# A change to a kernel

A Trainium2 kernel in raw Bass. Each change is traced through the code before it is run; then its result is given, and at the end why.

## The kernel

This version passes the check below. Parts that the changes do not touch are left out, as marked.

~~~python
from contextlib import ExitStack
import concourse.bass as bass
from concourse import mybir
ALU = mybir.AluOpType
# ... lines 5 to 11 stand in the diff
DH = 64
TOPK = 2
class Group:
    def __init__(self, reg, off=0):
        self.reg, self.off = reg, off
    def __add__(self, n):
        return Group(self.reg, self.off + n)
    def count(self, per, k):
        fixed = self.off * per + k
        return fixed if self.reg is None else self.reg * per + fixed
    def index(self):
        return self.count(1, 0)
def wait(eng, sem, g, per, k):
    v = g.count(per, k)
    if not isinstance(v, int) or v > 0:
        eng.wait_ge(sem, v)
def wait_apart(eng, sem, g, per, k, passed):
    wait(eng, sem, g, per, k)
    eng.sem_inc(passed, 1)
def audio_tower_kernel(nc, x, gamma, beta, tok_w, tok_b, w_qkv, w_out, b_out, sh_gate, sh_up, sh_down,
                       rt_gate, rt_up, rt_down, router_w, routing_bias, out):
    B, N, D = x.shape
    KEEP = int(N * 0.7)
    GB = 4
    NG = B // GB
    TOK = GB * KEEP
    NT = 3
    TT = TOK // NT
    D1 = 128
    D2 = D - D1
    INNER = HEADS * DH
    E = rt_gate.shape[0]
    NE = E + 1
    I = sh_gate.shape[1]
    IC = I // 128
    HC = NE * IC
    QK = 2 * INNER // 128
    OC = INNER // 128
    HU = 4
    UNITS = GB * HEADS // HU
# ... lines 52 to 62 stand in the diff
             if b * KEEP < (t + 1) * TT and (b + 1) * KEEP > t * TT]
    NP = len(PAIRS)
    with ExitStack() as ctx:
        def sb(name, shape, dt=F32):
            return ctx.enter_context(nc.sbuf_tensor(name, shape, dt))
        def sem(name):
            return ctx.enter_context(nc.semaphore(name))
        w_hi = sb("w_hi", [128, 2, WC], F32R)
        w_lo = sb("w_lo", [128, 2, WC], F32R)
        w_down = sb("w_down", [128, NE, IC, D])
        w_o = sb("w_o", [128, OC, D])
        w_router = sb("w_router", [128, E, D])
        ident = sb("ident", [128, 128])
# ... lines 76 to 83 stand in the diff
        neg_half = sb("neg_half", [128, GB])
        eps = sb("eps", [128, GB])
        xt = sb("xt", [N, GB, D])
        xc = sb("xc", [N, GB, D])
        bst = sb("bst", [N, GB, 6])
        mv = sb("mv", [N, GB, 2])
        rstd = sb("rstd", [N, GB])
        neg_mean = sb("neg_mean", [N, GB])
# ... lines 92 to 98 stand in the diff
        acc = sb("acc", [TT, NT, D])
        xn = sb("xn", [TT, NT, D])
        xs = sb("xs", [TT, NT, 3 * 128], F32R)
# ... lines 102 to 104 left out
        xT = sb("xT", [128, 3, TOK], F32R)
        yT = sb("yT", [128, 3, TOK], F32R)
        qk = sb("qk", [128, QK, TOK])
        oT = qk[:, 0:OC, :]
        v1 = sb("v1", [KEEP, GB, HEADS, VW])
        def pairs_of(u):
            return [divmod(HU * (u // 2) + i, PH) for i in range(HU)]
        p = sb("p", [KEEP, 2, HU, KEEP])
# ... lines 113 to 123 stand in the diff
        pr = sb("pr", [TT, NT, E])
        cmp = sb("cmp", [TT, NT, 6])
        keep = sb("keep", [TT, NT, E])
        den = sb("den", [TT, NT, 2])
        rden = sb("rden", [TT, NT])
        cw = sb("cw", [TT, NT, E])
        ps = ctx.enter_context(nc.psum_tensor("ps", [128, 8, 512], F32))
        GU0 = 4
# ... lines 132 to 144 stand in the diff
            return ps[0:parts, k, 0:cols]
        DVE_OUT = [n for n in range(NPR) if n % 4 == 3]
        ACT_OUT = [n for n in range(NPR) if n % 4 != 3]
        def copied(eng, g, n):
            d, a = sum(m <= n for m in DVE_OUT), sum(m <= n for m in ACT_OUT)
            wait(eng, S["prj_a"], g, len(ACT_OUT), a)
            wait(eng, S["prj_d"], g, len(DVE_OUT), d)
        TERMS = [("lo", 0, 0), ("hi", 0, 2), ("lo", 1, 1), ("hi", 1, 1), ("hi", 0, 0)]
        half = {"hi": w_hi, "lo": w_lo}
        CS = 4 * NT
        block = ctx.enter_context(nc.Block())
# ... lines 156 to 162 stand in the diff
                sp.dma_start(xt[:, :, :], src.rearrange("b n d -> n b d")).then_inc(S["ld_x"], 16)
            def load_piece(k):
                if k >= 2:
                    if k - 2 < NPQ:
                        sp.wait_ge(S["w_los_d"], k - 1)
# ... lines 168 to 174 stand in the diff
                    parts = [(gt, 0, I), (up, I, 2 * I)]
                for w, a, b in parts:
                    sp.dma_start(stage[:, k % 2, 0, a:b], w[0:D1, :]).then_inc(S[f"ld_w{k % 2}"], 16)
# ... lines 178 to 197 stand in the diff
                load_piece(k)
            sp.dma_start(w_o[:, :, :], w_out.rearrange("(c p) d -> p c d", p=128)).then_inc(S["ld_small"], 16)
            sp.dma_start(w_down[:, 0, :, :], sh_down.rearrange("(c p) d -> p c d", p=128)).then_inc(S["ld_small"], 16)
# ... lines 201 to 216 stand in the diff
            step(Group(None, NG - 2), True, True, False)
            step(Group(None, NG - 1), True, False, False)
            store(Group(None, NG - 1))
            sp.wait_ge(S["st_out"], 16 * NG)
        @block.tensor
        def _(pe):
            mm = nc.tensor.matmul
            def rank_rows(g):
                wait(pe, S["f_score"], g, 1, 1)
                wait(pe, S["xev_d"], g + -1, 1, 1)
                for b in range(GB):
# ... lines 228 to 247 stand in the diff
                        last = mm(ps[:, banks[k], t * TT:(t + 1) * TT], xs[:, t, 128 * k:128 * (k + 1)].bitcast(F32),
                                  ident[0:TT, 0:TT], start=True, stop=True, is_transpose=True)
                    last.then_inc(done, 1)
# ... lines 251 to 257 stand in the diff
                wait(pe, S["xev_d"], g, 1, 1)
                for n in range(NPR):
                    bk = GU0 + n % 4
                    if n < 4:
                        wait(pe, S["comb"], g + -2, CS, CS)
                    else:
                        m = n - 4
                        if m in DVE_OUT:
# ... lines 266 to 297 stand in the diff
                    wait(pe, S["ssub"], g, UNITS, u - 1)
                r = DH * (u % 2)
                for i, (b, c) in enumerate(pairs_of(u)):
                    last = mm(ps[0:KEEP, u % 2, i * KEEP:(i + 1) * KEEP], qk[r:r + DH, c, KEEP * b:KEEP * (b + 1)],
                              qk[r:r + DH, QK // 2 + c, KEEP * b:KEEP * (b + 1)], start=True, stop=True)
                last.then_inc(S["s_pe"], 1)
            def transpose_p(g, u):
                wait(pe, S["sexp"], g, UNITS, u + 1)
                if u > 0:
                    wait(pe, S["pte"], g, UNITS, u)
                for k in range(HU):
                    last = mm(ps[0:KEEP, 2, k * KEEP:(k + 1) * KEEP], p[:, u % 2, k, :], ident[0:KEEP, 0:KEEP],
                              start=True, stop=True, is_transpose=True)
                last.then_inc(S["t_pe"], 1)
# ... lines 312 to 320 stand in the diff
                    last = mm(ps[0:KEEP, 3, i * VW:(i + 1) * VW], pT[:, u % 2, i, :], v1[:, b, 2 * c + u % 2, :],
                              start=True, stop=True)
                last.then_inc(S["pv_pe"], 1)
            def gate_up(g, c, projected):
                if c == 0:
                    wait(pe, S["yev_a"], g, 2, 2)
                    wait(pe, S["yev_d"], g, 1, 1)
                    if g.reg is None and g.off == 0:
                        pe.wait_ge(S["w_his"], NPW)
# ... lines 330 to 337 left out
                for up in range(2):
                    dst = bank(GU0 + 2 * (c % 2) + up, 128, TOK)
                    c0 = 3 * INNER + e * 2 * I + up * I + 128 * ic
                    for k, (hl, wc, xk) in enumerate(TERMS):
                        last = mm(dst, half[hl][:, wc, c0:c0 + 128], yT[:, xk, :], start=(k == 0), stop=(k == 4))
                    last.then_inc(S["up_pe" if up else "gate_pe"], 1)
            def down(g, n):
                t, pair = divmod(n, 2)
                if n == 0:
                    wait(pe, S["hts"], g, HC, HC)
                    if g.reg is None and g.off == 0:
                        pe.wait_ge(S["ld_small"], 16 * (1 + NE))
                if n >= 4:
                    wait(pe, S["comb"], g, CS, 2 * (n - 3))
                for e in range(2):
                    for c in range(IC):
                        ex = 2 * pair + e
                        last = mm(ps[0:TT, GU0 + n % 4, D * e:D * (e + 1)], hT[:, ex * IC + c, TT * t:TT * (t + 1)],
                                  w_down[:, ex, c, :], start=(c == 0), stop=(c == IC - 1))
                last.then_inc(S["dn_pe"], 1)
            def out_to_features(g, c):
# ... lines 359 to 363 left out
                for b in range(GB):
                    last = mm(ps[:, c % 2, KEEP * b:KEEP * (b + 1)], o[:, b * PH + c, :],
                              ident[0:KEEP, 0:KEEP], start=True, stop=True, is_transpose=True)
                last.then_inc(S["ot_pe"], 1)
            def project_out(g, nxt):
# ... lines 369 to 374 left out
                for t in range(NT):
                    dst = ps[0:TT, 1, t * D:(t + 1) * D] if t < NT - 1 else ps[0:TT, 2, 0:D]
                    for c in range(OC):
                        last = mm(dst, oT[:, c, TT * t:TT * (t + 1)], w_o[:, c, :], start=(c == 0), stop=(c == OC - 1))
                    if t >= NT - 2:
                        last.then_inc(S["wo_pe"], 1)
            def experts_to_features(g):
                wait(pe, S["y_hi"], g, 1, 1)
                wait(pe, S["y_lo"], g, 1, 1)
                to_features((2, 0, 1), S["yt_pe"])
            def step(g, ffn, nxt, nxt2, attn=True):
# ... lines 386 to 410 stand in the diff
                    project_out(g, nxt)
                if nxt:
                    project(g + 1, g + 2 if nxt2 else None, g)
                elif attn:
                    experts_to_features(g)
# ... lines 416 to 422 stand in the diff
            with pe.Fori(1, NG - 2) as i:
                step(Group(i), True, True, True)
            step(Group(None, NG - 2), True, True, False)
            step(Group(None, NG - 1), True, False, False)
            step(Group(None, NG), True, False, False, attn=False)
        @block.scalar
        def _(act):
            af = nc.scalar.activation
# ... lines 431 to 443 stand in the diff
                af(xs[:, :, 0:D], xn[:, :, :], ACT.Copy).then_inc(S["x_hi"], 1)
            def high_part_experts(g, nxt):
                wait(act, S["y_norm"], g, 1, 1)
                if nxt:
                    wait(act, S["xt_pe"], g + 1, 3, 3)
                af(xs[:, :, 0:D], xn[:, :, :], ACT.Copy).then_inc(S["y_hi"], 1)
            def centre(g):
                wait(act, S["f_negmu"], g, 1, 1)
                wait(act, S["f_dot"], g, GB, 0)
                for b in range(GB):
                    af(xc[:, b, :], xt[:, b, :], ACT.Identity, bias=neg_mean[:, b:b + 1]).then_inc(S["f_xc"], 1)
            def features(dst, k, bk, src, g, done):
                wait(act, src, g, 3, k + 1)
# ... lines 457 to 468 stand in the diff
                af(v, v, ACT.Exp, scale=SCALE).then_inc(S["sexp"], 1)
            def copy_pT(g, u):
                wait(act, S["t_pe"], g, UNITS, u + 1)
                if u >= 2:
                    wait(act, S["pv_pe"], g, UNITS, u - 1)
                af(pT[:, u % 2, :, :], bank(2, KEEP, HU * KEEP).rearrange("q (a n) -> q a n", a=HU),
                   ACT.Copy).then_inc(S["pte"], 1)
# ... lines 476 to 480 left out
            def out_features(g, c):
                wait(act, S["ot_pe"], g, OC, c + 1)
                af(oT[:, c, :], bank(c % 2, 128, TOK), ACT.Copy).then_inc(S["oev_a"], 1)
            def router_exp(g):
                wait(act, S["rz"], g, 1, 1)
                af(ez[:, :, :], z[:, :, :], ACT.Exp, scale=-1.0).then_inc(S["rexp"], 1)
            def step(g, ffn, nxt, nxt2, attn=True):
                for s in range(UNITS + 1):
                    if ffn and s >= 1:
                        tanh_gate(g + -1, s - 1)
                    if attn and s < UNITS:
# ... lines 492 to 499 stand in the diff
                if nxt:
# ... lines 501 to 523 stand in the diff
            first = Group(None)
            split_weights(0)
# ... lines 526 to 540 stand in the diff
            step(Group(None, NG - 2), True, True, False)
            step(Group(None, NG - 1), True, False, False)
            step(Group(None, NG), True, False, False, attn=False)
        @block.vector
        def _(dve):
# ... lines 546 to 553 stand in the diff
                    v.bn_stats(bst[:, b, :], xt[:, b, :]).then_inc(S["f_bn"], 1)
                wait(dve, S["f_bn"], g, GB, GB)
                wait_apart(dve, S["f_eps"], g, 1, 0, S["passed_d"])
# ... lines 557 to 571 left out
            def rank(g, b):
# ... lines 573 to 576 left out
                v.tensor_scalar(junk[:, 0, :], row, s, None, ALU.is_gt, ALU.add,
                                accum_out=rk[:, 0, b:b + 1]).then_inc(S["f_rank"], 1)
                wait(dve, S["f_rank"], g, 2 * GB, 2 * b)
                v.scalar_tensor_tensor(out=junk[:, 1, :], in0=row, scalar=s, in1=earlier[:, :], op0=ALU.is_equal,
                                       op1=ALU.mult, accum_out=rk[:, 1, b:b + 1]).then_inc(S["f_rank"], 1)
            def masks(g):
                wait(dve, S["f_rank"], g, 2 * GB, 2 * GB)
                v.tensor_tensor(rk[:, 2, :], rk[:, 0, :], rk[:, 1, :], ALU.add).then_inc(S["f_rk"], 1)
                wait(dve, S["f_rk"], g, 3, 1)
                v.tensor_scalar(rk[:, 3, :], rk[:, 2, :], float(KEEP), 4096.0, ALU.is_ge, ALU.mult).then_inc(S["f_rk"], 1)
# ... lines 587 to 598 stand in the diff
                wait_apart(dve, S[k + "_bn"], g, NT, NT, S["passed_d"])
                for t in range(NT):
                    v.bn_aggr(lmv[:, t, :], lst[:, t, :]).then_inc(S[k + "_aggr"], 1)
            def normalise(src, g, k, other, split):
# ... lines 603 to 605 left out
                for t in range(NT):
                    last = v.tensor_scalar(xn[:, t, :], src[:, t, :], lmv[:, t, 0:1], lrs[:, t:t + 1],
                                           ALU.subtract, ALU.mult)
                last.then_inc(S[k + "_norm"], 1)
            def features(dst, bk, src, g, done):
                wait(dve, src, g, 3, 2)
# ... lines 612 to 623 stand in the diff
                                AX_X, ALU.max).then_inc(S["smax"], 1)
            def shift_scores(g, u):
                wait(dve, S["smax"], g, UNITS, u + 1)
                if u >= 2:
                    wait(dve, S["t_pe"], g, UNITS, u - 1)
                v.tensor_tensor(p[:, u % 2, :, :], bank(u % 2, KEEP, HU * KEEP).rearrange("q (a m) -> q a m", a=HU),
                                mx[:, u % 2, :].unsqueeze(2).to_broadcast([KEEP, HU, KEEP]),
                                ALU.subtract).then_inc(S["ssub"], 1)
            def row_sums(g, u):
                wait(dve, S["pv_pe"], g, UNITS, u + 1)
                s = bank(3, KEEP, HU * VW).rearrange("q (a d) -> q a d", a=HU)
                v.reciprocal(rsum[:, u % 2, :], s[:, :, DH]).then_inc(S["orec"], 1)
            def normalise_out(g, u):
# ... lines 637 to 643 stand in the diff
                                ALU.mult).then_inc(S["onm"], 1)
            def gated(g, c):
# ... lines 646 to 655 left out
            def out_features(g, c):
                wait(dve, S["ot_pe"], g, OC, c + 1)
                v.tensor_copy(oT[:, c, :], bank(c % 2, 128, TOK)).then_inc(S["oev_d"], 1)
            def combine(g, n):
                t, pair = divmod(n, 2)
                if n == 0:
                    wait(dve, S["cws"], g, 1, 1)
                    wait(dve, S["st_out"], g, 16, 0)
                wait(dve, S["dn_pe"], g, 2 * NT, n + 1)
                bk = ps[0:TT, GU0 + n % 4, :]
                a = acc[:, t, :]
                def mine(k):
                    wait(dve, S["comb"], g, CS, 4 * t + k)
                if pair == 0:
                    v.tensor_tensor(a, bk[:, 0:D], h2[:, t, :], ALU.add).then_inc(S["comb"], 1)
                    mine(1)
                    v.scalar_tensor_tensor(out=a, in0=bk[:, D:2 * D], scalar=cw[:, t, 0:1], in1=a, op0=ALU.mult,
                                           op1=ALU.add).then_inc(S["comb"], 1)
                else:
                    mine(2)
                    v.scalar_tensor_tensor(out=a, in0=bk[:, 0:D], scalar=cw[:, t, 1:2], in1=a, op0=ALU.mult,
                                           op1=ALU.add).then_inc(S["comb"], 1)
                    mine(3)
                    v.scalar_tensor_tensor(out=a, in0=bk[:, D:2 * D], scalar=cw[:, t, 2:3], in1=a, op0=ALU.mult,
                                           op1=ALU.add).then_inc(S["comb"], 1)
# ... lines 681 to 709 left out
            def step(g, ffn, nxt, nxt2, attn=True):
                for s in range(UNITS + 1):
# ... lines 712 to 724 left out
                    if attn and s < UNITS:
                        row_max(g, s)
                    if ffn and s >= 2:
# ... lines 728 to 733 stand in the diff
                    gated(g + -1, HC - 1)
                if attn:
                    normalise_out(g, UNITS - 2)
                if ffn:
                    hidden(g + -1, HC - 1)
                if attn:
                    row_sums(g, UNITS - 1)
                    normalise_out(g, UNITS - 1)
# ... lines 742 to 748 stand in the diff
                if ffn:
                    combine(g + -1, 1)
                if nxt:
                    normalise(h, g + 1, "x", "y", g + -1)
                if ffn:
                    combine(g + -1, 2)
                if attn:
# ... lines 756 to 771 stand in the diff
                    residual(g)
                    ln_stats(h2, g, "y")
                if nxt:
                    projected(g + 1, 3)
# ... lines 776 to 793 left out
                if nxt:
                    projected(g + 1, 15)
                if attn:
# ... lines 797 to 804 stand in the diff
                                   op1=ALU.add, accum_out=score0[:, 0:1]).then_inc(S["c_bw"], 1)
            dve.wait_ge(S["c_bw"], 1)
            v.tensor_tensor(score0[:, 0:1], score0[:, 0:1], score0[:, 1:2], ALU.add).then_inc(S["c_s0"], 1)
            first = Group(None)
            dve.wait_ge(S["ld_bias"], 48)
# ... lines 810 to 814 left out
            dve.wait_ge(S["c_s0"], 1)
            score_stats(first)
# ... lines 817 to 829 stand in the diff
            features(xT, 3, S["xt_pe"], first, S["xev_d"])
            score_dots(first + 1)
            for n in DVE_OUT:
# ... lines 833 to 844 left out
        def _(pool):
            q = nc.gpsimd
            q.memset(ident[:, :], 0.0).then_inc(S["c_ident"], 1)
            q.memset(earlier[:, :], 1.0).then_inc(S["c_mask"], 1)
# ... lines 849 to 851 left out
            q.affine_select(out=ident[:, :], in_=ident[:, :], compare_op=ALU.not_equal, fill=1.0, base=0,
                            pattern=[[-1, 128]], channel_multiplier=1).then_inc(S["c_ident"], 1)
            pool.wait_ge(S["c_mask"], 1)
            q.affine_select(out=earlier[:, :], in_=earlier[:, :], compare_op=ALU.is_gt, fill=0.0, base=0,
                            pattern=[[-1, N]], channel_multiplier=1).then_inc(S["c_mask"], 1)
# ... lines 857 to 864 stand in the diff
                wait(pool, S["f_scale"], g, 1, 0)
                q.tensor_tensor(rstd[:, :], mv[:, :, 1], eps[0:N, 0:GB], ALU.add).then_inc(S["f_eps"], 1)
                wait(pool, S["f_eps"], g, 1, 1)
                q.tensor_tensor(rstd[:, :], rstd[:, :], neg_half[0:N, 0:GB], ALU.pow).then_inc(S["f_rstd"], 1)
            def ln_rstd(g, k):
                wait(pool, S[k + "_aggr"], g, NT, NT)
                q.tensor_tensor(lrs[:, :], lmv[:, :, 1], eps[0:TT, 0:NT], ALU.add).then_inc(S[k + "_eps"], 1)
                wait(pool, S[k + "_eps"], g, 1, 1)
                q.tensor_tensor(lrs[:, :], lrs[:, :], neg_half[0:TT, 0:NT], ALU.pow).then_inc(S[k + "_rstd"], 1)
            def low_part(g, k):
                wait(pool, S[k + "_hi"], g, 1, 1)
# ... lines 876 to 883 stand in the diff
            def router_pick(g):
                wait(pool, S["rprob"], g, 1, 1)
                wait(pool, S["comb"], g, CS, 0)
# ... lines 887 to 889 left out
                q.tensor_tensor(cmp[:, :, 2], p1, p2, ALU.subtract).then_inc(S["rcmp"], 1)
                wait_apart(pool, S["rcmp"], g, 4, 1, S["passed_p"])
# ... lines 892 to 903 left out
                q.tensor_tensor(den[:, :, 0], keep[:, :, 0], keep[:, :, 1], ALU.add).then_inc(S["rkeep"], 1)
                wait(pool, S["rkeep"], g, 4, 3)
                q.tensor_tensor(den[:, :, 1], den[:, :, 0], keep[:, :, 2], ALU.add).then_inc(S["rkeep"], 1)
                wait(pool, S["rden_s"], g, 1, 1)
                q.tensor_tensor(cw[:, :, :], keep[:, :, :], rden[:, :].unsqueeze(2).to_broadcast([TT, NT, E]),
# ... lines 909 to 922 stand in the diff
                    ln_rstd(g, "y")
                if nxt:
                    residual_bias(g + 1)
                if attn:
                    low_part(g, "y")
# ... lines 928 to 939 stand in the diff
            step(Group(None, NG - 2), True, True, False)
            step(Group(None, NG - 1), True, False, False)
            step(Group(None, NG), True, False, False, attn=False)
# ... lines 943 to 963 left out
~~~

## The check

Each version is built for the chip and then run in the instruction-level simulator with its race detector on. The run must end, and the outputs must be finite and agree with the reference within bounds. A version can fail by a data race, a semaphore race, a deadlock, NaN or inf, wrong values, a read of memory that it has not written, or a refusal by the build. The simulator fills memory that was never written with NaN and refuses most reads of bytes that still belong to an earlier tile.

## Change 1, to the kernel above

~~~diff
--- before.py
+++ after.py
@@ -5,7 +5,9 @@
 ACT = mybir.ActivationFunctionType
 F32 = mybir.dt.float32
 F32R = mybir.dt.float32r
+F16 = mybir.dt.float16
 I16 = mybir.dt.int16
+U32 = mybir.dt.uint32
 AX_X = mybir.AxisListType.X
 LN_EPS = 1e-5
 HEADS = 12
@@ -52,11 +54,13 @@
     PH = HEADS // 2
     VH = INNER // 2
     VW = DH + 1
-    NPR = QK + 2 * GB
+    NV = 2 * NT
+    NPR = NV + QK
     WC = 3 * INNER + NE * 2 * I
     PIECE = 768
     NPQ = 3 * INNER // PIECE
     NPW = WC // PIECE
+    PIECES = [2, 0, 1] + list(range(NPQ, NPW))
     SCALE = DH ** -0.5
     assert TOK % NT == 0 and TOK <= 512 and NE * IC == UNITS and 2 * I == PIECE and E == 3 and TOPK == 2
     PAIRS = [(b, t) for b in range(GB) for t in range(NT)
@@ -76,8 +80,7 @@
         earlier = sb("earlier", [N, N])
         place = sb("place", [N, NP, TT], I16)
         gw = sb("gw", [128, D])
-        brow = sb("brow", [128, D])
-        wrow = sb("wrow", [128, D])
+        token = sb("token", [N, GB], F16)
         bias_o = sb("bias_o", [128, D])
         bias_r = sb("bias_r", [128, E])
         score0 = sb("score0", [128, 2])
@@ -92,7 +95,9 @@
         score = sb("score", [N, 3, GB])
         junk = sb("junk", [N, 2, N])
         rk = sb("rk", [N, 4, GB])
-        mask = sb("mask", [N, NP, TT])
+        row0 = sb("row0", [TT, NT])
+        idx = sb("idx", [TT, NT], U32)
+        mask = sb("mask", [N, NP, TT], F16)
         h = sb("h", [TT, NT, D])
         hb = sb("hb", [TT, NT, D])
         h2 = sb("h2", [TT, NT, D])
@@ -113,11 +118,16 @@
         pT = sb("pT", [KEEP, 2, HU, KEEP])
         mx = sb("mx", [KEEP, 2, HU])
         rsum = sb("rsum", [KEEP, 2, HU])
-        o = sb("o", [KEEP, GB * PH, 2 * DH])
+        o_v = sb("o_v", [128, GB * PH * 2 * DH])
+        o = o_v[0:KEEP, :].rearrange("q (n d) -> q n d", d=2 * DH)
+        vt = o_v[0:TT, 0:NT * HEADS * VW].rearrange("q (t n) -> q t n", t=NT)
+        vth = o_v[0:TT, 0:NT * HEADS * VW].rearrange("q (t a d) -> q t a d", t=NT, a=HEADS)
         hT = sb("hT", [128, HC, TOK])
         th = sb("th", [128, 2, TOK])
         stage = hT[:, :, :].rearrange("p c n -> p (c n)")[:, 0:4 * PIECE].rearrange(
             "p (r a n) -> p r a n", r=2, a=2)
+        spare = hT[:, :, :].rearrange("p c n -> p (c n)")[:, 4 * PIECE:4 * PIECE + 2 * D]
+        wrow, brow = spare[:, 0:D], spare[:, D:2 * D]
         z = sb("z", [TT, NT, E])
         rjunk = sb("rjunk", [TT, E, D])
         ez = sb("ez", [TT, NT, E])
@@ -132,13 +142,13 @@
         names = """ld_const ld_bias ld_w0 ld_w1 ld_x st_out ld_small
             c_ident c_mask c_ones c_neg c_gw c_bw c_s0 c_rw w_his w_los_d w_los_p
             f_bn f_aggr f_negmu f_eps f_rstd f_xc f_dot f_scale f_score f_bc f_rank f_rk f_mask
-            sel hev hbs
+            f_sel f_row f_idx ld_h ld_v v_ones hbs
             x_bn x_aggr x_eps x_rstd x_norm x_hi x_lo
             y_bn y_aggr y_eps y_rstd y_norm y_hi y_lo
             xt_pe xev_a xev_d prj prj_a prj_d
             s_pe smax ssub sexp t_pe pte pv_pe orec onm ot_pe oev_a oev_d wo_pe h2s
             yt_pe yev_a yev_d gate_pe up_pe tanhs silus hts dn_pe comb
-            passed_d passed_p
+            passed_d passed_p passed_s
             rdot rz rexp rone rprob rcmp rkeep rden_s cws""".split()
         S = {n: sem("s_" + n) for n in names}
         def bank(k, parts, cols):
@@ -156,7 +166,7 @@
         @block.sync
         def _(sp):
             def bcast(dst, src, done):
-                sp.dma_start(dst[:, :], src.partition_broadcast(128)).then_inc(S[done], 16)
+                sp.dma_start(dst, src.partition_broadcast(128)).then_inc(S[done], 16)
             def load_x(g):
                 v = g.index()
                 src = x[v * GB:v * GB + GB] if isinstance(v, int) else x[bass.ds(v * GB, GB), :, :]
@@ -168,7 +178,8 @@
                     else:
                         sp.wait_ge(S["w_los_p"], k - 1 - NPQ)
                 if k < NPQ:
-                    parts = [(w_qkv[:, PIECE * k:PIECE * (k + 1)], 0, PIECE)]
+                    c = PIECES[k]
+                    parts = [(w_qkv[:, PIECE * c:PIECE * (c + 1)], 0, PIECE)]
                 else:
                     e = k - NPQ
                     gt, up = (sh_gate, sh_up) if e == 0 else (rt_gate[e - 1], rt_up[e - 1])
@@ -178,20 +189,28 @@
                     sp.dma_start(stage[0:D2, k % 2, 1, a:b], w[D1:D, :]).then_inc(S[f"ld_w{k % 2}"], 16)
                     sp.dma_start(stage[D2:2 * D2, k % 2, 1, a:b], w[D1:D, :]).then_inc(S[f"ld_w{k % 2}"], 16)
             def store(g):
-                sp.wait_ge(S["comb"], g.count(CS, CS))
+                wait_apart(sp, S["comb"], g, CS, CS, S["passed_s"])
                 v = g.index()
                 flat = out.rearrange("b k d -> (b k) d")
                 dst = flat[v * TOK:(v + 1) * TOK] if isinstance(v, int) else flat[bass.ds(v * TOK, TOK), :]
                 sp.dma_start(dst.rearrange("(t q) d -> q t d", t=NT), acc[:, :, :]).then_inc(S["st_out"], 16)
+            def align_v(g):
+                wait_apart(sp, S["v_ones"], g, 1, 1, S["passed_s"])
+                wait_apart(sp, S["prj_a"], g, len(ACT_OUT), sum(n < NV for n in ACT_OUT), S["passed_s"])
+                wait_apart(sp, S["prj_d"], g, len(DVE_OUT), sum(n < NV for n in DVE_OUT), S["passed_s"])
+                for b, t in PAIRS:
+                    lo, hi = max(b * KEEP, t * TT), min((b + 1) * KEEP, (t + 1) * TT)
+                    sp.dma_start(v1[lo - b * KEEP:hi - b * KEEP, b, :, :].rearrange("q a d -> q (a d)"),
+                                 vt[lo - t * TT:hi - t * TT, t, :]).then_inc(S["ld_v"], 16)
             load_x(Group(None))
-            bcast(gw, gamma, "ld_const")
+            bcast(gw[:, :], gamma, "ld_const")
             bcast(wrow, tok_w, "ld_const")
             bcast(brow, beta, "ld_const")
             sp.dma_start(score0[:, 1:2], tok_b.partition_broadcast(128)).then_inc(S["ld_const"], 16)
             load_piece(0)
             load_piece(1)
-            bcast(bias_o, b_out, "ld_bias")
-            bcast(bias_r, routing_bias, "ld_bias")
+            bcast(bias_o[:, :], b_out, "ld_bias")
+            bcast(bias_r[:, :], routing_bias, "ld_bias")
             sp.dma_start(rjunk[:, :, :].rearrange("q e d -> q (e d)"),
                          router_w.rearrange("d e -> (d e)").partition_broadcast(TT)).then_inc(S["ld_bias"], 16)
             for k in range(2, NPQ):
@@ -201,16 +220,20 @@
             for e in range(E):
                 sp.dma_start(w_down[:, e + 1, :, :],
                              rt_down[e].rearrange("(c p) d -> p c d", p=128)).then_inc(S["ld_small"], 16)
-            sp.wait_ge(S["sel"], 2)
+            sp.wait_ge(S["f_dot"], GB)
             load_x(Group(None, 1))
             for k in range(NPQ, NPW):
+                if k == NPQ + 2:
+                    align_v(Group(None))
                 load_piece(k)
             def step(g, ffn, nxt, nxt2):
                 if nxt2:
-                    wait(sp, S["sel"], g + 1, 2, 2)
+                    wait_apart(sp, S["f_dot"], g + 1, GB, GB, S["passed_s"])
                     load_x(g + 2)
                 if ffn:
                     store(g + -1)
+                if nxt:
+                    align_v(g + 1)
             step(Group(None), False, True, True)
             with sp.Fori(1, NG - 2) as i:
                 step(Group(i), True, True, True)
@@ -228,20 +251,14 @@
                     last = mm(ps[0:N, 3, b * N:(b + 1) * N], score[:, 2, b:b + 1].to_broadcast([N, N]),
                               ident[0:N, 0:N], start=True, stop=True, is_transpose=True)
                 last.then_inc(S["f_bc"], 1)
-            def select(g, tiles):
-                if 0 in tiles:
-                    wait(pe, S["f_mask"], g, GB, GB)
-                    wait(pe, S["ld_x"], g, 16, 16)
-                    wait(pe, S["pte"], g, UNITS, 0)
-                for t in tiles:
-                    if t == NT - 1:
-                        wait(pe, S["onm"], g, UNITS, 0)
+            def select(g):
+                wait(pe, S["f_mask"], g, GB, GB)
+                for t in range(NT):
                     mine = [n for n, (b, u) in enumerate(PAIRS) if u == t]
-                    dst = ps[0:TT, 2, t * D:(t + 1) * D] if t < NT - 1 else ps[0:TT, 3, 0:D]
                     for n in mine:
-                        last = mm(dst, mask[:, n, :], xt[:, PAIRS[n][0], :], start=(n == mine[0]), stop=(n == mine[-1]))
-                    if t >= NT - 2:
-                        last.then_inc(S["sel"], 1)
+                        last = mm(ps[0:TT, 3, 4 * t:4 * t + 1], mask[:, n, :], token[:, PAIRS[n][0]:PAIRS[n][0] + 1],
+                                  start=(n == mine[0]), stop=(n == mine[-1]))
+                last.then_inc(S["f_sel"], 1)
             def to_features(banks, done):
                 for k in range(3):
                     for t in range(NT):
@@ -251,7 +268,10 @@
             def tokens_to_features(g):
                 wait(pe, S["x_hi"], g, 1, 1)
                 wait(pe, S["x_lo"], g, 1, 1)
+                wait(pe, S["pte"], g, UNITS, 0)
+                wait(pe, S["onm"], g, UNITS, 0)
                 wait(pe, S["oev_a"], g, OC // 2, 0)
+                wait(pe, S["f_idx"], g, 1, 1)
                 to_features((2, 3, 0), S["xt_pe"])
             def project(g, rows, experts):
                 wait(pe, S["xev_a"], g, 2, 2)
@@ -266,32 +286,32 @@
                             wait(pe, S["prj_d"], g, len(DVE_OUT), DVE_OUT.index(m) + 1)
                         else:
                             wait(pe, S["prj_a"], g, len(ACT_OUT), ACT_OUT.index(m) + 1)
-                    if g.reg is None and g.off == 0:
-                        k = min(n * 128 // PIECE, NPQ - 1)
-                        if n in (0, PIECE // 128, QK):
-                            pe.wait_ge(S["w_his"], k + 1)
-                            pe.wait_ge(S["w_los_d"], k + 1)
-                    if n < QK:
+                    if g.reg is None and g.off == 0 and (n == 0 or n >= NV and (n - NV) % (PIECE // 128) == 0):
+                        k = 1 if n == 0 else 2 + (n - NV) // (PIECE // 128)
+                        pe.wait_ge(S["w_his"], k)
+                        pe.wait_ge(S["w_los_d"], k)
+                    if n >= NV:
+                        c = n - NV
                         dst = bank(bk, 128, TOK)
                     else:
-                        b, f = divmod(n - QK, 2)
-                        dst = bank(bk, KEEP, VH)
+                        t, f = divmod(n, 2)
+                        dst = bank(bk, TT, VH)
                     for k, (hl, wc, xk) in enumerate(TERMS):
                         w = half[hl]
-                        if n < QK:
-                            last = mm(dst, w[:, wc, 128 * n:128 * (n + 1)], xT[:, xk, :], start=(k == 0), stop=(k == 4))
+                        if n >= NV:
+                            last = mm(dst, w[:, wc, 128 * c:128 * (c + 1)], xT[:, xk, :], start=(k == 0), stop=(k == 4))
                         else:
                             c0 = 2 * INNER + VH * f
-                            last = mm(dst, xT[:, xk, KEEP * b:KEEP * (b + 1)], w[:, wc, c0:c0 + VH],
+                            last = mm(dst, xT[:, xk, TT * t:TT * (t + 1)], w[:, wc, c0:c0 + VH],
                                       start=(k == 0), stop=(k == 4))
                     last.then_inc(S["prj"], 1)
-                    if n == 6 and rows is not None:
+                    if n == 5 and rows is not None:
                         rank_rows(rows)
-                    if n == 15 and experts is not None:
+                    if n == 13 and experts is not None:
                         experts_to_features(experts)
             def scores(g, u):
                 if u == 0:
-                    copied(pe, g, QK - 1)
+                    copied(pe, g, NPR - 1)
                     wait(pe, S["yev_d"], g + -1, 1, 1)
                     wait(pe, S["yev_a"], g + -1, 2, 2)
                 if u >= 2:
@@ -312,9 +332,9 @@
             def weigh_v(g, u, ranked=False):
                 wait(pe, S["pte"], g, UNITS, u + 1)
                 if u == 0:
-                    copied(pe, g, NPR - 1)
+                    wait(pe, S["ld_v"], g, 16 * NP, 16 * NP)
                 if u == 0 and ranked:
-                    wait(pe, S["f_rank"], g + 1, 2 * GB, 2 * GB)
+                    wait(pe, S["f_idx"], g + 1, 1, 1)
                 if u > 0:
                     wait(pe, S["onm"], g, UNITS, u)
                 for i, (b, c) in enumerate(pairs_of(u)):
@@ -386,25 +406,25 @@
                 for s in range(UNITS + 1):
                     if attn and s < UNITS:
                         scores(g, s)
+                    if nxt and s == 0:
+                        select(g + 1)
                     if ffn and s >= 1:
                         gate_up(g + -1, s - 1, attn)
                     if attn and s >= 1:
                         transpose_p(g, s - 1)
                     if attn and s >= 2:
                         weigh_v(g, s - 2, nxt)
-                if nxt:
-                    select(g + 1, range(NT - 1))
+                if ffn:
+                    down(g + -1, 0)
                 if attn:
                     weigh_v(g, UNITS - 1)
                 if ffn:
-                    down(g + -1, 0)
-                if nxt:
-                    select(g + 1, [NT - 1])
+                    down(g + -1, 1)
                 for c in range(OC):
                     if attn:
                         out_to_features(g, c)
-                    if ffn and c + 1 < 2 * NT:
-                        down(g + -1, c + 1)
+                    if ffn and c + 2 < 2 * NT:
+                        down(g + -1, c + 2)
                 if nxt:
                     tokens_to_features(g + 1)
                 if attn:
@@ -416,7 +436,7 @@
             pe.wait_ge(S["c_ident"], 2)
             first = Group(None)
             rank_rows(first)
-            select(first, range(NT))
+            select(first)
             tokens_to_features(first)
             project(first, first + 1, None)
             step(first, False, True, True)
@@ -431,13 +451,8 @@
             def split_weights(k):
                 loads = sum(3 if m < NPQ else 6 for m in range(k % 2, k + 1, 2))
                 act.wait_ge(S[f"ld_w{k % 2}"], 16 * loads)
-                af(w_hi[:, :, PIECE * k:PIECE * (k + 1)], stage[:, k % 2, :, :], ACT.Copy).then_inc(S["w_his"], 1)
-            def copy_selected(g):
-                wait(act, S["sel"], g, 2, 1)
-                wait(act, S["hbs"], g, 1, 0)
-                af(h[:, 0:2, :], ps[0:TT, 2, 0:2 * D].rearrange("q (t d) -> q t d", t=2), ACT.Copy).then_inc(S["hev"], 1)
-                wait(act, S["sel"], g, 2, 2)
-                af(h[:, 2, :], ps[0:TT, 3, 0:D], ACT.Copy).then_inc(S["hev"], 1)
+                c = PIECES[k]
+                af(w_hi[:, :, PIECE * c:PIECE * (c + 1)], stage[:, k % 2, :, :], ACT.Copy).then_inc(S["w_his"], 1)
             def high_part_tokens(g):
                 wait(act, S["x_norm"], g, 1, 1)
                 wait(act, S["yt_pe"], g + -1, 3, 0)
@@ -457,12 +472,12 @@
                 af(dst[:, k, :], bank(bk, 128, TOK), ACT.Copy).then_inc(done, 1)
             def projected(g, n):
                 wait(act, S["prj"], g, NPR, n + 1)
-                if n < QK:
-                    af(qk[:, n, :], bank(GU0 + n % 4, 128, TOK), ACT.Copy).then_inc(S["prj_a"], 1)
+                if n >= NV:
+                    af(qk[:, n - NV, :], bank(GU0 + n % 4, 128, TOK), ACT.Copy).then_inc(S["prj_a"], 1)
                 else:
-                    b, f = divmod(n - QK, 2)
-                    af(v1[:, b, f * 6:f * 6 + 6, 0:DH],
-                       bank(GU0 + n % 4, KEEP, VH).rearrange("q (a d) -> q a d", d=DH), ACT.Copy).then_inc(S["prj_a"], 1)
+                    t, f = divmod(n, 2)
+                    af(vth[:, t, f * 6:f * 6 + 6, 0:DH],
+                       bank(GU0 + n % 4, TT, VH).rearrange("q (a d) -> q a d", d=DH), ACT.Copy).then_inc(S["prj_a"], 1)
             def exponentials(g, u):
                 wait(act, S["ssub"], g, UNITS, u + 1)
                 v = p[:, u % 2, :, :]
@@ -492,8 +507,8 @@
                         exponentials(g, s)
                     if attn and s >= 1:
                         copy_pT(g, s - 1)
-                if nxt:
-                    copy_selected(g + 1)
+                    if not ffn and s % 3 == 1 and s < UNITS:
+                        split_weights(NPQ + s // 3)
                 if attn:
                     out_features(g, 0)
                     out_features(g, 2)
@@ -501,23 +516,24 @@
                     high_part_tokens(g + 1)
                 if attn:
                     out_features(g, 4)
+                if nxt:
+                    features(xT, 0, 2, S["xt_pe"], g + 1, S["xev_a"])
+                    features(xT, 2, 0, S["xt_pe"], g + 1, S["xev_a"])
                 if nxt2:
                     centre(g + 2)
                 if nxt:
-                    features(xT, 0, 2, S["xt_pe"], g + 1, S["xev_a"])
-                    features(xT, 2, 0, S["xt_pe"], g + 1, S["xev_a"])
                     for n in ACT_OUT[0:5]:
                         projected(g + 1, n)
                 if attn:
                     high_part_experts(g, nxt)
                 if nxt:
-                    for n in ACT_OUT[5:12]:
+                    for n in ACT_OUT[5:11]:
                         projected(g + 1, n)
                 if attn:
                     features(yT, 0, 2, S["yt_pe"], g, S["yev_a"])
                     features(yT, 2, 1, S["yt_pe"], g, S["yev_a"])
                 if nxt:
-                    for n in ACT_OUT[12:]:
+                    for n in ACT_OUT[11:]:
                         projected(g + 1, n)
                 if attn:
                     router_exp(g)
@@ -526,15 +542,12 @@
             centre(first)
             for k in range(1, NPQ):
                 split_weights(k)
-            copy_selected(first)
             high_part_tokens(first)
             centre(first + 1)
             features(xT, 0, 2, S["xt_pe"], first, S["xev_a"])
             features(xT, 2, 0, S["xt_pe"], first, S["xev_a"])
             for n in ACT_OUT:
                 projected(first, n)
-            for k in range(NPQ, NPW):
-                split_weights(k)
             step(first, False, True, True)
             with act.Fori(1, NG - 2) as i:
                 step(Group(i), True, True, True)
@@ -546,8 +559,9 @@
             v = nc.vector
             def split_low(k):
                 dve.wait_ge(S["w_his"], k + 1)
-                v.tensor_tensor(w_lo[:, :, PIECE * k:PIECE * (k + 1)], stage[:, k % 2, :, :],
-                                w_hi[:, :, PIECE * k:PIECE * (k + 1)].bitcast(F32), ALU.subtract).then_inc(S["w_los_d"], 1)
+                c = PIECES[k]
+                v.tensor_tensor(w_lo[:, :, PIECE * c:PIECE * (c + 1)], stage[:, k % 2, :, :],
+                                w_hi[:, :, PIECE * c:PIECE * (c + 1)].bitcast(F32), ALU.subtract).then_inc(S["w_los_d"], 1)
             def score_stats(g):
                 wait(dve, S["ld_x"], g, 16, 16)
                 for b in range(GB):
@@ -587,12 +601,20 @@
                 wait(dve, S["f_rk"], g, 3, 2)
                 v.tensor_tensor(rk[:, 3, :], rk[:, 3, :], rk[:, 2, :], ALU.add).then_inc(S["f_rk"], 1)
                 wait(dve, S["f_rk"], g, 3, 3)
-                wait(dve, S["sel"], g, 2, 0)
+                wait(dve, S["f_sel"], g, 1, 0)
                 for b in range(GB):
                     mine = [n for n, (c, t) in enumerate(PAIRS) if c == b]
                     a, z_ = mine[0], mine[-1] + 1
                     v.tensor_scalar(mask[:, a:z_, :], place[:, a:z_, :], rk[:, 3, b:b + 1], None,
                                     ALU.is_equal).then_inc(S["f_mask"], 1)
+            def kept_numbers(g):
+                wait(dve, S["f_sel"], g, 1, 1)
+                wait(dve, S["f_row"], g, 1, 1)
+                wait(dve, S["ld_h"], g, 16 * NT, 0)
+                v.tensor_tensor(idx[:, :], ps[0:TT, 3, 0:4 * NT].rearrange("q (t c) -> q t c", c=4)[:, :, 0], row0[:, :],
+                                ALU.add).then_inc(S["f_idx"], 1)
+                wait(dve, S["f_idx"], g, 1, 1)
+                v.tensor_scalar(row0[:, :], row0[:, :], float(GB * N), None, ALU.add).then_inc(S["f_row"], 1)
             def ln_stats(src, g, k):
                 for t in range(NT):
                     v.bn_stats(lst[:, t, :], src[:, t, :]).then_inc(S[k + "_bn"], 1)
@@ -612,12 +634,12 @@
                 v.tensor_copy(dst[:, 1, :], bank(bk, 128, TOK)).then_inc(done, 1)
             def projected(g, n):
                 wait(dve, S["prj"], g, NPR, n + 1)
-                if n < QK:
-                    v.tensor_copy(qk[:, n, :], bank(GU0 + n % 4, 128, TOK)).then_inc(S["prj_d"], 1)
+                if n >= NV:
+                    v.tensor_copy(qk[:, n - NV, :], bank(GU0 + n % 4, 128, TOK)).then_inc(S["prj_d"], 1)
                 else:
-                    b, f = divmod(n - QK, 2)
-                    v.tensor_copy(v1[:, b, f * 6:f * 6 + 6, 0:DH],
-                                  bank(GU0 + n % 4, KEEP, VH).rearrange("q (a d) -> q a d", d=DH)).then_inc(S["prj_d"], 1)
+                    t, f = divmod(n, 2)
+                    v.tensor_copy(vth[:, t, f * 6:f * 6 + 6, 0:DH],
+                                  bank(GU0 + n % 4, TT, VH).rearrange("q (a d) -> q a d", d=DH)).then_inc(S["prj_d"], 1)
             def row_max(g, u):
                 wait(dve, S["s_pe"], g, UNITS, u + 1)
                 v.tensor_reduce(mx[:, u % 2, :], bank(u % 2, KEEP, HU * KEEP).rearrange("q (a m) -> q a m", a=HU),
@@ -637,7 +659,7 @@
                 s = bank(3, KEEP, HU * VW).rearrange("q (a d) -> q a d", a=HU)
                 wait(dve, S["orec"], g, UNITS, u + 1)
                 if u == 0:
-                    wait(dve, S["ot_pe"], g, OC, 0)
+                    wait(dve, S["ld_v"], g, 16 * NP, 16 * NP)
                 k = HU * (u // 2)
                 v.tensor_tensor(o[:, k:k + HU, DH * (u % 2):DH * (u % 2 + 1)], s[:, :, 0:DH],
                                 rsum[:, u % 2, :].unsqueeze(2).to_broadcast([KEEP, HU, DH]),
@@ -728,6 +750,8 @@
                         hidden(g + -1, s - 2)
                     if attn and s < UNITS:
                         shift_scores(g, s)
+                    if nxt and s == 0:
+                        kept_numbers(g + 1)
                 if attn:
                     row_sums(g, UNITS - 2)
                 if ffn:
@@ -742,7 +766,7 @@
                 if ffn:
                     combine(g + -1, 0)
                 if nxt:
-                    wait(dve, S["hev"], g + 1, 2, 2)
+                    wait(dve, S["ld_h"], g + 1, 16 * NT, 16 * NT)
                     ln_stats(h, g + 1, "x")
                 if attn:
                     out_features(g, 1)
@@ -756,16 +780,16 @@
                     out_features(g, 3)
                 if ffn:
                     combine(g + -1, 3)
-                if ffn:
-                    combine(g + -1, 4)
-                if attn:
-                    out_features(g, 5)
                 if nxt2:
                     score_stats(g + 2)
                 if ffn:
+                    combine(g + -1, 4)
+                if attn:
+                    out_features(g, 5)
+                if nxt:
+                    features(xT, 3, S["xt_pe"], g + 1, S["xev_d"])
+                if ffn:
                     combine(g + -1, 5)
-                if nxt:
-                    features(xT, 3, S["xt_pe"], g + 1, S["xev_d"])
                 if nxt2:
                     score_dots(g + 2)
                 if attn:
@@ -797,8 +821,6 @@
                     features(yT, 0, S["yt_pe"], g, S["yev_d"])
                 if nxt2:
                     masks(g + 2)
-                if nxt:
-                    projected(g + 1, 19)
             dve.wait_ge(S["ld_const"], 16 * 4)
             v.tensor_tensor(gw[:, :], gw[:, :], wrow[:, :], ALU.mult).then_inc(S["c_gw"], 1)
             v.tensor_tensor_reduce(out=brow[:, :], in0=brow[:, :], in1=wrow[:, :], scale=1.0, scalar=0.0, op0=ALU.mult,
@@ -817,13 +839,15 @@
             split_low(0)
             score_dots(first)
             split_low(1)
-            dve.wait_ge(S["c_mask"], 2 + NP)
+            dve.wait_ge(S["c_mask"], 2 + NP + 1)
             for b in range(GB):
                 rank(first, b)
             masks(first)
+            v.memset(row0[:, :], 0.0).then_inc(S["f_row"], 1)
+            kept_numbers(first)
             for k in range(2, NPQ):
                 split_low(k)
-            dve.wait_ge(S["hev"], 2)
+            dve.wait_ge(S["ld_h"], 16 * NT)
             ln_stats(h, first, "x")
             normalise(h, first, "x", "y", first + -1)
             score_stats(first + 1)
@@ -857,8 +881,8 @@
             for n, (b, t) in enumerate(PAIRS):
                 q.iota(place[:, n, :], pattern=[[1, TT]], base=TT * t - KEEP * b,
                        channel_multiplier=0).then_inc(S["c_mask"], 1)
-            for b in range(GB):
-                q.memset(v1[:, b, :, DH], 1.0).then_inc(S["c_ones"], 1)
+            q.iota(token[:, :], pattern=[[N, GB]], base=0, channel_multiplier=1,
+                   allow_small_or_imprecise_dtypes=True).then_inc(S["c_mask"], 1)
             pool.wait_ge(S["c_neg"], 2)
             def score_rstd(g):
                 wait(pool, S["f_aggr"], g, GB, GB)
@@ -876,8 +900,18 @@
                 q.tensor_tensor(xs[:, :, D:D + D2], xn[:, :, D1:D], xs[:, :, D1:D].bitcast(F32), ALU.subtract)
                 q.tensor_tensor(xs[:, :, 2 * 128:3 * 128], xn[:, :, 0:D1], xs[:, :, 0:D1].bitcast(F32),
                                 ALU.subtract).then_inc(S[k + "_lo"], 1)
+            def gather(g):
+                wait(pool, S["f_idx"], g, 1, 1)
+                wait(pool, S["hbs"], g, 1, 0)
+                wait_apart(pool, S["x_norm"], g, 1, 0, S["passed_p"])
+                for t in range(NT):
+                    pool.indirect_dma_start(h[:, t, :], None, x.rearrange("b n d -> (b n) d"),
+                                            bass.IndirectOffsetOnAxis(ap=idx[:, t:t + 1], axis=0)).then_inc(S["ld_h"], 16)
+            def ones_of_v(g):
+                wait_apart(pool, S["ot_pe"], g, OC, 0, S["passed_p"])
+                q.memset(vth[:, :, :, DH], 1.0).then_inc(S["v_ones"], 1)
             def residual_bias(g):
-                wait(pool, S["hev"], g, 2, 2)
+                wait(pool, S["ld_h"], g, 16 * NT, 16 * NT)
                 wait(pool, S["h2s"], g, 2, 0)
                 q.tensor_tensor(hb[:, :, :], h[:, :, :], bias_o[0:TT, :].unsqueeze(1).to_broadcast([TT, NT, D]),
                                 ALU.add).then_inc(S["hbs"], 1)
@@ -909,14 +943,21 @@
                                 ALU.mult).then_inc(S["cws"], 1)
             def split_low(k):
                 pool.wait_ge(S["w_his"], k + 1)
-                q.tensor_tensor(w_lo[:, :, PIECE * k:PIECE * (k + 1)], stage[:, k % 2, :, :],
-                                w_hi[:, :, PIECE * k:PIECE * (k + 1)].bitcast(F32), ALU.subtract).then_inc(S["w_los_p"], 1)
+                c = PIECES[k]
+                q.tensor_tensor(w_lo[:, :, PIECE * c:PIECE * (c + 1)], stage[:, k % 2, :, :],
+                                w_hi[:, :, PIECE * c:PIECE * (c + 1)].bitcast(F32), ALU.subtract).then_inc(S["w_los_p"], 1)
             def step(g, ffn, nxt, nxt2, attn=True):
+                if nxt:
+                    gather(g + 1)
                 if ffn:
                     router_pick(g + -1)
+                else:
+                    for k in range(NPQ, NPW):
+                        split_low(k)
                 if nxt:
                     ln_rstd(g + 1, "x")
                     low_part(g + 1, "x")
+                    ones_of_v(g + 1)
                 if nxt2:
                     score_rstd(g + 2)
                 if attn:
@@ -928,12 +969,12 @@
             first = Group(None)
             score_rstd(first)
             pool.wait_ge(S["ld_bias"], 48)
+            gather(first)
+            ones_of_v(first)
             ln_rstd(first, "x")
             low_part(first, "x")
             score_rstd(first + 1)
             residual_bias(first)
-            for k in range(NPQ, NPW):
-                split_low(k)
             step(first, False, True, True)
             with pool.Fori(1, NG - 2) as i:
                 step(Group(i), True, True, True)
~~~

### Trace

1. Hunks in order.
 - F16, U32 and constants: `NV = 2 * NT` = 6, `NPR` = 6 + 12 = 18, `PIECES` = [2, 0, 1, 3..6].
 - Buffers: `token`, `row0` and `idx` added; `mask` becomes F16; `brow`/`wrow` move into `hT` as `spare`; `vt`/`vth` alias `o_v`, which also holds `o`.
 - Semaphores: `sel`/`hev` go; `f_sel f_row f_idx ld_h ld_v v_ones passed_s` arrive.
 - SP: piece order, `align_v` (DMAs `vt` to `v1`), and `load_x` gated by `f_dot`.
 - PE: `select` writes 3 columns of bank 3; V is projected first in TT rows; `rank_rows` at n=5, experts at n=13; `down` moves earlier.
 - ACT: `copy_selected` goes; late weight splits enter the first step; `centre` moves.
 - DVE: `kept_numbers`; waits on `ld_h`/`ld_v`; `score_stats` and `features(xT)` move up.
 - Pool: `token` iota, `gather`, `ones_of_v`; `split_low` enters the first step.

2. Shapes. `stage[D2:2 * D2]` and `xs` of 384 = D + D2 + 128 give D=192, D2=64. INNER=768, I=384, IC=3, HC=12, UNITS=12, NPQ=3, NPW=7. `o_v` has 4·6·128 = 3072 elements and `vt` needs 3·12·65 = 2340, so it fits. `spare` ends at 3072+384 = 3456 and `hT` has 12·TOK, so TOK ≥ 288 is needed. N comes from the unseen inputs; the printed lines cannot settle this.

3. Index values. `token[q,b]` = N·b + q, below 512 because four N-wide rows share bank 3, so it is exact in fp16. `mask` is 0 or 1, and each output element sums one token number in fp32. `row0` starts at 0 and grows by `GB * N`, giving rows of `(b n)`. `idx` is U32 from exact integers. `f_row`: the memset makes 1, group 0 waits 1 and makes 2, group 1 waits 2. `f_idx` is waited before `row0` is rewritten. The index is right in the first and later groups.

4. Is `token` ready when PE reads it? Pool's iota raises `c_mask` to 2+NP+1, DVE waits that before `rank`, and PE waits `f_mask`. Ordered.

5. Bank 3. `rank_rows(g+2)` at n=5 waits `xev_d` of g+1. DVE ranks, then `f_mask` frees `select`. `select` starts three groups one after another in columns 0, 4, 8; the skill page on PSUM says a start clears bits, not data, so finished columns survive. `kept_numbers` waits `f_sel`; `weigh_v(g,0)` waits `f_idx` of g+1. `tokens_to_features` waits `onm` = 12·(g+1) and `f_idx`. In the preamble, where no `onm` exists, `f_idx`=1 covers the DVE read. No bank-3 overlap.

6. Removed selection waits on banks 2 and 3. `tokens_to_features` uses (2, 3, 0) and gains `wait(pe, S["pte"], g, UNITS, 0)`, which frees bank 2; `oev_a` still frees bank 0. Closed.

7. `vt` against `o`. Could ones or V copies for g+1 overwrite `o` of g? `ones_of_v(g+1)` waits `ot_pe` = 6(g+1), every transpose of g. V copies wait `prj`, raised by PE matmuls issued after those transposes; matmuls complete in program order by the TensorE skill page. The other direction: `normalise_out(g,0)` waits `ld_v` 16·NP·(g+1), so the DMA has finished reading.

8. `v1`. `align_v(g+1)` waits `v_ones`, hence `ot_pe` of g, hence every `weigh_v(g)`. It waits `prj_a` 14(g+1)+5 (n=0,1,2,4,5) and `prj_d` 4(g+1)+1 (n=3). The pairs cover all KEEP rows and all 780 columns, ones included. `weigh_v` waits the full `ld_v`.

9. `h` and `xt`. `gather(g+1)` waits `f_idx`, `hbs` of g and `x_norm` of g, the printed readers of `h`. `kept_numbers` waits `ld_h` of prior groups before rewriting `idx`. PE no longer reads `xt`; its readers are `bn_stats` and `centre`, and `f_dot` follows the `xc` that `centre` writes (the dot body is left out).

10. Weight pieces. V columns begin at 1536, piece 2, loaded as k=0; n=0 waits 1. n=6 waits 2 (piece 0), n=12 waits 3 (piece 1). Copies: 14 on ACT, DVE has 3, 7, 11, 15. ACT slices 0:5, 5:11, 11: cover all fourteen.

11. Deadlock in the first step? SP's `align_v(0)` comes before k=5 and waits `v_ones` (Pool preamble) and V copies (ACT and DVE preambles). k=5 needs `w_los_p` 1, from Pool's `split_low(3)`, after ACT's split at s=1. ACT splits 3, 4, 5, 6 at s=1, 4, 7, 10. Pool reaches splits after `gather(1)`, which needs `f_idx`, made at DVE s=0 from PE `select(1)`, after `scores(0,0)`. None waits back on Pool's splits. k=6 needs `w_los_p` 2, from s=4. No cycle.

12. Deadlock in a middle step? PE `down(0)` waits twelve `hts`; DVE's `hidden(11)` follows `normalise_out(10)`, fed by `weigh_v(10)`, issued earlier. `down(4)`, at c=2, needs `comb` 2, from `combine(0)`; `down(5)` needs `combine(1)`. Pool's `ones_of_v` waits six `ot_pe`; the sixth needs DVE `out_features(3)`, ahead of `score_stats(g+2)`, so `score_rstd` is not circular.

13. Experts at n=13 need `y_hi` and `y_lo`. ACT writes `y_hi` before copying 6 onward; PE reaches 13 after copy 9. The old program needed `y_norm` before DVE's copy 15, since PE n=12 needed ACT copy 8 behind that wait, so DVE has normalised already. n=14..17 need copies 10..13: ACT's 10, 12 and 13 are all before ACT's yT waits, and 11 is DVE's, before DVE's own yT wait. `rank_rows` at 5 instead of 6 falls between DVE copies 3 and 7 either way.

14. Last trip. The step at NG-1 has no `nxt`, so no select, gather, ones or align; `ranked` is false. The tail step has `attn=False` and `ffn=True`, so it splits nothing. SP's stores count to 16·NG.

15. Spare memory: `wrow`/`brow` are read by DVE in the preamble; DVE's `hidden` writes `hT` a step later, and stage pieces stop at 3072. A wait on `c_ones`, whose increments are gone, appears in no printed line.

16. Forecast: nothing traced fails. The riskiest access is the aliased `vt`/`o`, closed by `wait(dve, S["ld_v"], g, 16 * NP, 16 * NP)` and the `ot_pe` wait in `ones_of_v`. The remaining doubt lies in the semaphore checker and unseen lines. A pass is expected.

Verdict before the run: it passes the check (chance of passing: 77 in 100).

### Result

The version passed the check.

## Why change 1 passed

A near version deadlocked:

~~~text
DeadlockException: Deadlock detected!
simulate(): machine quiescent with 14 timeline(s) still parked — deadlock:
  Core 0: ACT waits for DVE, DVE waits for PE, PE waits for SP, SP waits for PL, PL waits for ACT.
  The program has branches, so an instruction said to be still to come may never run.
  Core 0: ACT is stuck at I-2697 (Activation, kernel.py:483): s_ssub (Sem160) is 3 and must be >= 4. DVE I-3541 (TensorTensor, kernel.py:650) would add 1, but comes 5 instructions after I-3533, where DVE is stuck; 44 more instructions would add to it.
  Core 0: DVE is stuck at I-
~~~

From that version to this one:

~~~diff
--- before.py
+++ after.py
@@ -195,4 +195,12 @@
                 dst = flat[v * TOK:(v + 1) * TOK] if isinstance(v, int) else flat[bass.ds(v * TOK, TOK), :]
                 sp.dma_start(dst.rearrange("(t q) d -> q t d", t=NT), acc[:, :, :]).then_inc(S["st_out"], 16)
+            def align_v(g):
+                wait_apart(sp, S["v_ones"], g, 1, 1, S["passed_s"])
+                wait_apart(sp, S["prj_a"], g, len(ACT_OUT), sum(n < NV for n in ACT_OUT), S["passed_s"])
+                wait_apart(sp, S["prj_d"], g, len(DVE_OUT), sum(n < NV for n in DVE_OUT), S["passed_s"])
+                for b, t in PAIRS:
+                    lo, hi = max(b * KEEP, t * TT), min((b + 1) * KEEP, (t + 1) * TT)
+                    sp.dma_start(v1[lo - b * KEEP:hi - b * KEEP, b, :, :].rearrange("q a d -> q (a d)"),
+                                 vt[lo - t * TT:hi - t * TT, t, :]).then_inc(S["ld_v"], 16)
             load_x(Group(None))
             bcast(gw[:, :], gamma, "ld_const")
@@ -216,13 +224,7 @@
             load_x(Group(None, 1))
             for k in range(NPQ, NPW):
+                if k == NPQ + 2:
+                    align_v(Group(None))
                 load_piece(k)
-            def align_v(g):
-                wait_apart(sp, S["v_ones"], g, 1, 1, S["passed_s"])
-                wait_apart(sp, S["prj_a"], g, len(ACT_OUT), sum(n < NV for n in ACT_OUT), S["passed_s"])
-                wait_apart(sp, S["prj_d"], g, len(DVE_OUT), sum(n < NV for n in DVE_OUT), S["passed_s"])
-                for b, t in PAIRS:
-                    lo, hi = max(b * KEEP, t * TT), min((b + 1) * KEEP, (t + 1) * TT)
-                    sp.dma_start(v1[lo - b * KEEP:hi - b * KEEP, b, :, :].rearrange("q a d -> q (a d)"),
-                                 vt[lo - t * TT:hi - t * TT, t, :]).then_inc(S["ld_v"], 16)
             def step(g, ffn, nxt, nxt2):
                 if nxt2:
@@ -233,5 +235,4 @@
                 if nxt:
                     align_v(g + 1)
-            align_v(Group(None))
             step(Group(None), False, True, True)
             with sp.Fori(1, NG - 2) as i:
~~~

The easiest place to break is the first step's ring through all five queues. `weigh_v(0, 0)` on PE waits for `ld_v`, which `align_v(Group(None))` raises on SP. SP is in order, so that call must precede any piece that needs a split which ACT makes only after `weigh_v(0, 0)`: the s = 4 split is one, while the s = 1 split is not, since the near version's ACT had passed it.

Piece 5 waits for `w_los_p` 1 and piece 6 for 2, from Pool's `split_low(3)` and `split_low(4)`. Those need ACT's splits at s = 1 and s = 4. `if k == NPQ + 2:` puts the alignment before piece 5. It then needs Pool's preamble ones, the V copies of the ACT and DVE preambles, the `f_dot` of DVE's preamble that SP waits for ahead of the loop, and pieces 3 and 4, gated by `w_los_d` alone.

The near version called `align_v` after the whole loop, so SP likely stopped at piece 6. The message shows ACT with `s_ssub` 3 of 4, so in `exponentials` of s = 3, before the s = 4 split. Its ring closes: ACT on DVE, DVE on PE (likely `pv_pe`), PE on SP (likely `ld_v`), SP on PL (likely `w_los_p` 2), PL on ACT (likely `w_his` 5). The DVE detail is cut off.

The deciding rule comes from the code: a queue's later work cannot feed a wait ahead of it.

On a chip. No chip run of this version is shown, and a pass in the simulator leaves that open.

The trace in hindsight. The forecast was right. Step 11 decided it: it set `align_v(0)` before k=5, listed its sources as preamble work, and put ACT's splits at s = 1, 4, 7, 10. The near run supports that placement.



Recounted: 14 ACT and 4 DVE copies, five and one of them for V; 2340 of 3072 elements in `o_v`; `spare` ending at 3456, so TOK of at least 288.

The pass settles, for the simulator, step 2's open size, step 15's `c_ones` and step 16's doubt about the semaphore checker. Step 9 (dot body), step 12 (the waits in `out_to_features`) and step 13 (placement of DVE's copies and `rank_rows`) rested partly on left-out lines.

To carry over. When a load queue gains a transfer that a later stage waits for, list every wait ahead of it on that in-order queue. Check that none needs work which another engine issues only after that stage has moved.
